# Locally connected convolution, nearest-neighbour graph attention and normalisation over image batches

A Trainium2 kernel in raw Bass, and a series of changes to it. Each change is traced through the code, then its result is given.

The kernel runs in phases that pass their results through DRAM tensors: input normalisation, a convolution with its own weights at each position, feature preparation, neighbour attention and output normalisation. In `convolve`, TensorE turns each weight block into PSUM tensor `w_ps`, ScalarE copies it to `w_turned`, TensorE multiplies it with `windows` into `conv_ps`, and VectorE moves the result to `conv_sb`. In `prepare`, groups of four images alternate between two buffer halves indexed by `par`: GpSimd loads them, VectorE and ScalarE compute, TensorE builds the table, and the results are stored from the SP queue. Within a phase the engines are ordered against each other by counting semaphores, several of which start with a credit, so that the first trips find their slots free.

## The inputs

The reference program's inputs, by name, type and shape:

~~~text
x: float32 [32, 32, 56, 56]
L0_conv_weight: float32 [32, 3136, 288]
L0_conv_bias: float32 [32, 3136]
L1_conv_W_emb: float32 [32, 32]
L1_conv_b_emb: float32 [32]
L1_conv_W_att: float32 [64, 1]
L1_conv_b_att: float32 [1]
L1_conv_W_conv: float32 [64, 32]
L1_conv_b_conv: float32 [32]
L1_conv_gamma: float32 [32]
L1_conv_beta: float32 [32]
~~~

## The kernel

This version passes the check below. Parts that the changes do not touch are left out, as marked.

~~~python
from contextlib import ExitStack
import concourse.bass as bass
from concourse import mybir
FP32 = mybir.dt.float32
U32 = mybir.dt.uint32
ALU = mybir.AluOpType
ACT = mybir.ActivationFunctionType
AX = mybir.AxisListType
BATCH, C, H, W = 32, 32, 56, 56
N = H * W
K = 3
IN_DIM = C * K * K
NEIGHBOURS = 16
P = 128
PER = P // C
GROUPS = BATCH // PER
HP, WP = H + 2, W + 2
EPS = 1e-5
CH = 448
NCH = N // CH
QN = N // PER
QH = H // PER
ROWLEN = C + 2
TCOLS = 112
TSTEP = N // TCOLS
def gate(engine, sem, value, passed):
    engine.wait_ge(sem, value)
    engine.sem_inc(passed, 1)
def normalise_input(nc, x, xg):
    x_rows = x.rearrange("b c h w -> (b c) (h w)")
    with ExitStack() as stack:
        enter = stack.enter_context
        x_in = enter(nc.sbuf_tensor("x_in", [P, 2, N], FP32))
        padded = enter(nc.sbuf_tensor("padded", [P, 2, H, WP], FP32))
        stats = enter(nc.sbuf_tensor("stats", [P, 2, NCH, 6], FP32))
        moments = enter(nc.sbuf_tensor("moments", [P, 2, 2], FP32))
        std = enter(nc.sbuf_tensor("std", [P, 2], FP32))
        scale = enter(nc.sbuf_tensor("scale", [P, 2], FP32))
        shift = enter(nc.sbuf_tensor("shift", [P, 2], FP32))
        eps = enter(nc.sbuf_tensor("eps", [P, 1], FP32))
        zero_row = enter(nc.sbuf_tensor("zero_row", [C, BATCH * WP], FP32))
        x_loaded0 = enter(nc.semaphore("n0_x_loaded0"))
        x_loaded1 = enter(nc.semaphore("n0_x_loaded1"))
        cleared = enter(nc.semaphore("n0_cleared"))
        chain = enter(nc.semaphore("n0_chain"))
        moments_ready = enter(nc.semaphore("n0_moments_ready"))
        std_ready = enter(nc.semaphore("n0_std_ready"))
        coef_ready = enter(nc.semaphore("n0_coef_ready"))
        normed = enter(nc.semaphore("n0_normed"))
        border_stored = enter(nc.semaphore("n0_border"))
        stored0 = enter(nc.semaphore("n0_stored0"))
        stored1 = enter(nc.semaphore("n0_stored1"))
# ... lines 53 to 56 left out
        @block.gpsimd
        def _(pool):
            with pool.Fori(0, GROUPS // 2) as i:
                for par in range(2):
                    g = i * 2 + par
                    pool.wait_ge(normed, g + 1)
                    pool.dma_start(x_in[:, par, :], x_rows[bass.ds(g * P, P), :]).then_inc(x_loaded[par], 16)
        @block.vector
        def _(dve):
            nc.vector.memset(padded[:], 0.0).then_inc(cleared, 1)
            nc.vector.memset(eps[:], EPS).then_inc(cleared, 1)
            nc.vector.memset(zero_row[:], 0.0).then_inc(cleared, 1)
            with dve.Fori(0, GROUPS // 2) as i:
                for par in range(2):
                    g = i * 2 + par
                    dve.wait_ge(x_loaded[par], 16 * i + 16)
                    for c in range(NCH):
                        nc.vector.bn_stats(stats[:, par, c, :], x_in[:, par, c * CH:(c + 1) * CH]).then_inc(chain, 1)
                    dve.wait_ge(chain, NCH)
                    nc.vector.bn_aggr(moments[:, par, :], stats[:, par, :, :].rearrange("p a b -> p (a b)")).then_inc(moments_ready, 1)
                    dve.wait_ge(std_ready, g + 1)
                    nc.vector.reciprocal(scale[:, par:par + 1], std[:, par:par + 1]).then_inc(chain, 1)
                    dve.wait_ge(chain, NCH + 1)
                    nc.vector.scalar_tensor_tensor(shift[:, par:par + 1], moments[:, par, 0:1], -1.0, scale[:, par:par + 1],
                                                   ALU.mult, ALU.mult).then_inc(coef_ready, 1)
                    dve.sem_clear(chain)
        @block.scalar
        def _(act):
            act.sem_inc(normed, x_free_credit)
            act.wait_ge(cleared, 3)
            with act.Fori(0, GROUPS // 2) as i:
                for par in range(2):
                    g = i * 2 + par
                    act.wait_ge(moments_ready, g + 1)
                    nc.scalar.activation(std[:, par:par + 1], moments[:, par, 1:2], ACT.Sqrt, bias=eps[:, 0:1]).then_inc(std_ready, 1)
                    act.wait_ge(coef_ready, g + 1)
                    act.wait_ge(stored[par], 16 * PER * (i + 1))
                    nc.scalar.activation(padded[:, par, :, 1:1 + W], x_in[:, par, :].rearrange("p (h w) -> p h w", w=W),
                                         ACT.Identity, bias=shift[:, par:par + 1], scale=scale[:, par:par + 1]).then_inc(normed, 1)
        @block.sync
        def _(sp):
            for par in range(2):
                sp.sem_inc(stored[par], 16 * PER)
            sp.wait_ge(cleared, 3)
            sp.dma_start(xg[:, 0, :, :].rearrange("c b w -> c (b w)"), zero_row[:, :]).then_inc(border_stored, 16)
            sp.dma_start(xg[:, HP - 1, :, :].rearrange("c b w -> c (b w)"), zero_row[:, :]).then_inc(border_stored, 16)
            with sp.Fori(0, GROUPS // 2) as i:
                for par in range(2):
                    g = i * 2 + par
                    sp.wait_ge(normed, g + 1 + x_free_credit)
                    for j in range(PER):
                        sp.dma_start(xg[:, 1:1 + H, bass.ds(g * PER + j, 1), :].rearrange("c h b w -> c h (b w)"),
                                       padded[C * j:C * (j + 1), par, :, :]).then_inc(stored[par], 16)
            sp.wait_ge(border_stored, 32)
            for par in range(2):
                sp.wait_ge(stored[par], 16 * PER * (GROUPS // 2 + 1))
def convolve(nc, weight, xg, conv):
    SLOTS = 4
    CHUNKS = W // (2 * SLOTS)
    KC = K * C
    with ExitStack() as stack:
        enter = stack.enter_context
        windows = enter(nc.sbuf_tensor("windows", [KC, 2, PER, BATCH * WP], FP32))
        w_in = enter(nc.sbuf_tensor("w_in", [P, 2, SLOTS, IN_DIM], FP32))
        w_turned = enter(nc.sbuf_tensor("w_turned", [KC, 4, K * P], FP32))
        conv_sb = enter(nc.sbuf_tensor("conv_sb", [P, BATCH, QN], FP32))
        ident = enter(nc.sbuf_tensor("ident_c", [P, P], FP32))
        w_ps = enter(nc.psum_tensor("w_ps", [P, 2, 512], FP32))
        conv_ps = enter(nc.psum_tensor("conv_ps", [P, 2, SLOTS, P], FP32))
        ident_ready = enter(nc.semaphore("c_ident"))
        win0 = enter(nc.semaphore("c_win0"))
        win1 = enter(nc.semaphore("c_win1"))
        w0 = enter(nc.semaphore("c_w0"))
        w1 = enter(nc.semaphore("c_w1"))
        turned = enter(nc.semaphore("c_turned"))
        wt_ready = enter(nc.semaphore("c_wt_ready"))
        multiplied = enter(nc.semaphore("c_multiplied"))
        copied = enter(nc.semaphore("c_copied"))
        out_stored = enter(nc.semaphore("c_out"))
        passed = enter(nc.semaphore("c_passed"))
        block = enter(nc.Block())
        win_loaded, w_loaded = [win0, win1], [w0, w1]
        xg_rows = xg.rearrange("c h b w -> c h (b w)")
        weight_rows = weight.rearrange("o p i -> o (p i)")
        TURN_FREE, WT_FREE, MUL_FREE, COPY_FREE = 2 * SLOTS, 2, 2 * W, 2
        def each_half(engine, body):
            with engine.Fori(0, QH // 2) as t:
                for r in range(2):
                    row = t * 2 + r
                    body(row, None, None, r, None)
                    with engine.Fori(0, CHUNKS) as j:
                        for u in range(2):
                            body(row, (row * CHUNKS + j) * (2 * SLOTS) + u * SLOTS, j, r, u)
        @block.sync
        def _(sp):
            def body(row, before, j, r, u):
                if u is None:
                    sp.wait_ge(multiplied, row * W + W)
                    for k in range(K):
                        sp.dma_start(windows[k:KC:K, r, :, :],
                                     xg_rows[:, bass.ds(row + k, PER, QH), :]).then_inc(win_loaded[r], 16)
                    return
                sp.wait_ge(turned, before + SLOTS)
                for q in range(PER):
                    at = (row * W + j * (2 * SLOTS) + (u * SLOTS + q * QN)) * IN_DIM
                    sp.dma_start(w_in[C * q:C * (q + 1), u, :, :].rearrange("o s i -> o (s i)"),
                                 weight_rows[:, bass.ds(at, SLOTS * IN_DIM)]).then_inc(w_loaded[u], 16)
            each_half(sp, body)
            for q in range(PER):
                sp.wait_ge(copied, QN // SLOTS + COPY_FREE)
                sp.dma_start(conv[:, :, q * QN:(q + 1) * QN].rearrange("b c n -> c b n"),
                             conv_sb[C * q:C * (q + 1), :, :]).then_inc(out_stored, 16)
            sp.wait_ge(out_stored, 16 * PER)
        @block.gpsimd
        def _(pool):
            nc.gpsimd.memset(ident[:], 0.0).then_inc(ident_ready, 1)
            pool.wait_ge(ident_ready, 1)
            nc.gpsimd.affine_select(out=ident[:], in_=ident[:], compare_op=ALU.not_equal, fill=1.0, base=0,
                                    pattern=[[-1, P]], channel_multiplier=1).then_inc(ident_ready, 1)
        @block.tensor
        def _(pe):
            pe.sem_inc(turned, TURN_FREE)
            pe.sem_inc(multiplied, MUL_FREE)
            pe.wait_ge(ident_ready, 2)
            def turn(before, s, u):
                pe.wait_ge(wt_ready, before + (s + 1))
                for k in range(K):
                    last = nc.tensor.transpose(w_ps[0:KC, s % 2, k * P:(k + 1) * P], w_in[:, u, s, k::K], ident[:])
                last.then_inc(turned, 1)
            def body(row, before, j, r, u):
                if u is None:
                    gate(pe, win_loaded[r], (row - r) * (8 * K) + 16 * K, passed)
                    return
                pe.wait_ge(w_loaded[u], (row * CHUNKS + j) * (16 * PER) + 16 * PER)
                turn(before, 0, u)
                pe.wait_ge(copied, (row * CHUNKS + j) * 2 + (u + 1))
                for s in range(SLOTS):
                    if s + 1 < SLOTS:
                        turn(before, s + 1, u)
                    pe.wait_ge(wt_ready, before + (s + 1 + WT_FREE))
                    for k in range(K):
                        x_k = windows[:, r, :, :].rearrange("p q (b w) -> p q b w", w=WP)[:, :, :, bass.ds(j * (2 * SLOTS) + (u * SLOTS + s + k), 1)]
                        last = nc.tensor.matmul(conv_ps[:, u, s, :], w_turned[:, s, k * P:(k + 1) * P], x_k,
                                                start=k == 0, stop=k == K - 1)
                    last.then_inc(multiplied, 1)
            each_half(pe, body)
        @block.scalar
        def _(act):
            act.sem_inc(wt_ready, WT_FREE)
            def body(row, before, j, r, u):
                if u is None:
                    return
                for s in range(SLOTS):
                    act.wait_ge(turned, before + (s + 1 + TURN_FREE))
                    act.wait_ge(multiplied, before + (s - SLOTS + 1 + MUL_FREE))
                    nc.scalar.activation(w_turned[:, s, :], w_ps[0:KC, s % 2, 0:K * P], ACT.Copy).then_inc(wt_ready, 1)
            each_half(act, body)
        @block.vector
        def _(dve):
            dve.sem_inc(copied, COPY_FREE)
            def body(row, before, j, r, u):
                if u is None:
                    return
                dve.wait_ge(multiplied, before + (SLOTS + MUL_FREE))
                for q in range(PER):
                    rows = slice(C * q, C * (q + 1))
                    last = nc.vector.tensor_copy(
                        conv_sb[rows, :, bass.ds(row * W + (j * (2 * SLOTS) + u * SLOTS), SLOTS)],
                        conv_ps[rows, u, :, C * q:C * q + BATCH].rearrange("p s b -> p b s"))
                last.then_inc(copied, 1)
            each_half(dve, body)
def prepare(nc, x, conv, bias, W_emb, W_att, feat, unit, base, half_sq, table):
    conv_rows, base_rows = conv.rearrange("b c n -> (b c) n"), base.rearrange("b c n -> (b c) n")
    x_rows = x.rearrange("b c h w -> (b c) (h w)")
    TBANK = 3
    TBANKS = -(-TSTEP // TBANK)
    TRING = 4
    TW = PER * ROWLEN
    STORES = 2 + 3 * PER
    with ExitStack() as stack:
        enter = stack.enter_context
        x1_sb = enter(nc.sbuf_tensor("x1_sb", [P, 2, N], FP32))
        x_sb = enter(nc.sbuf_tensor("x_sb", [P, 2, N], FP32))
        feat_sb = enter(nc.sbuf_tensor("feat_sb", [P, 2, N], FP32))
        unit_sb = enter(nc.sbuf_tensor("unit_sb", [P, 2, N], FP32))
        squares = enter(nc.sbuf_tensor("squares", [P, N], FP32))
        bias_sb = enter(nc.sbuf_tensor("bias_sb", [P, N], FP32))
        table_sb = enter(nc.sbuf_tensor("table_sb", [TCOLS, 2, PER, TSTEP, ROWLEN], FP32))
        half_sb = enter(nc.sbuf_tensor("half_sb", [PER, N], FP32))
        stats = enter(nc.sbuf_tensor("stats_p", [P, NCH, 6], FP32))
        small = enter(nc.sbuf_tensor("small", [P, 2, 8], FP32))
        eps = enter(nc.sbuf_tensor("eps_p", [P, 1], FP32))
        halves = enter(nc.sbuf_tensor("halves", [P, PER], FP32))
        to_table = enter(nc.sbuf_tensor("to_table", [P, PER, ROWLEN], FP32))
        w_emb_t = enter(nc.sbuf_tensor("w_emb_t", [C, PER, C], FP32))
        w_att = enter(nc.sbuf_tensor("w_att", [C, 2], FP32))
        half_ps = enter(nc.psum_tensor("half_ps", [P, 4, 512], FP32))
        table_ps = enter(nc.psum_tensor("table_ps", [P, TRING, 512], FP32))
        const_loaded = enter(nc.semaphore("p_const"))
        cleared = enter(nc.semaphore("p_cleared"))
        shares_made = enter(nc.semaphore("p_shares"))
        const_ready = enter(nc.semaphore("p_ready"))
        chain = enter(nc.semaphore("p_chain"))
        chain_act = enter(nc.semaphore("p_chain_act"))
        loaded0 = enter(nc.semaphore("p_loaded0"))
        loaded1 = enter(nc.semaphore("p_loaded1"))
        stored0 = enter(nc.semaphore("p_stored0"))
        stored1 = enter(nc.semaphore("p_stored1"))
        moments_ready = enter(nc.semaphore("p_moments"))
        std_ready = enter(nc.semaphore("p_std"))
        coef_ready = enter(nc.semaphore("p_coef"))
        feat_ready = enter(nc.semaphore("p_feat"))
        norm_ready = enter(nc.semaphore("p_norm"))
        rnorm_ready = enter(nc.semaphore("p_rnorm"))
        unit_ready = enter(nc.semaphore("p_unit"))
        squares_ready = enter(nc.semaphore("p_squares"))
        base_ready = enter(nc.semaphore("p_base"))
        half_made = enter(nc.semaphore("p_half_made"))
        half_ready = enter(nc.semaphore("p_half"))
        table_made = enter(nc.semaphore("p_table_made"))
        table_ready = enter(nc.semaphore("p_table"))
# ... lines 278 to 280 left out
        def col(par, i):
            return small[:, par, i:i + 1]
        @block.sync
        def _(sp):
# ... lines 285 to 292 left out
            with sp.Fori(0, GROUPS // 2) as i:
                for par in range(2):
                    g = i * 2 + par
                    sp.wait_ge(feat_ready, g + 1)
                    for b in range(PER):
                        sp.dma_start(feat[:, bass.ds((g * PER + b) * N, N)], feat_sb[C * b:C * (b + 1), par, :]).then_inc(stored[par], 16)
                    sp.wait_ge(base_ready, g + 1)
                    sp.dma_start(base_rows[bass.ds(g * P, P), :], x_sb[:, par, :]).then_inc(stored[par], 16)
                    sp.wait_ge(unit_ready, g + 1)
                    for b in range(PER):
# ... lines 303 to 312 left out
        def _(dve):
# ... lines 314 to 328 left out
            with dve.Fori(0, GROUPS // 2) as i:
                for par in range(2):
                    g = i * 2 + par
                    dve.wait_ge(loaded[par], i * 32 + 32)
                    x1_g = x1_sb[:, par, :]
                    nc.vector.tensor_tensor(x1_g, x1_g, x_sb[:, par, :], ALU.add).then_inc(chain, 1)
                    dve.wait_ge(chain, 1)
                    nc.vector.tensor_tensor(x1_g, x1_g, bias_sb[:, :], ALU.add).then_inc(chain, 1)
                    dve.wait_ge(chain, 2)
                    for c in range(NCH):
                        nc.vector.bn_stats(stats[:, c, :], x1_g[:, c * CH:(c + 1) * CH]).then_inc(chain, 1)
                    dve.wait_ge(chain, 2 + NCH)
                    nc.vector.bn_aggr(small[:, par, mean:var + 1], stats[:].rearrange("p a b -> p (a b)")).then_inc(moments_ready, 1)
                    dve.wait_ge(std_ready, g + 1)
                    nc.vector.reciprocal(col(par, scale), col(par, std)).then_inc(chain, 1)
                    dve.wait_ge(chain, 3 + NCH)
                    nc.vector.scalar_tensor_tensor(col(par, shift), col(par, mean), -1.0, col(par, scale),
                                                   ALU.mult, ALU.mult).then_inc(coef_ready, 1)
                    dve.wait_ge(norm_ready, g + 1)
                    nc.vector.tensor_scalar_max(col(par, rnorm), col(par, norm), 1e-12).then_inc(chain, 1)
                    dve.wait_ge(chain, 4 + NCH)
                    nc.vector.reciprocal(col(par, rnorm), col(par, rnorm)).then_inc(rnorm_ready, 1)
# ... lines 351 to 359 left out
        def _(act):
            act.wait_ge(const_ready, 1)
            with act.Fori(0, GROUPS // 2) as i:
                for par in range(2):
# ... lines 364 to 367 left out
                    nc.scalar.activation(feat_sb[:, par, :], x1_sb[:, par, :], ACT.Identity, bias=col(par, shift),
                                         scale=col(par, scale)).then_inc(feat_ready, 1)
                    act.wait_ge(half_made, g * NCH + 1)
                    act.wait_ge(feat_ready, g + 1)
                    nc.scalar.activation(squares[:, :], feat_sb[:, par, :], ACT.Square,
                                         accum_out=col(par, sumsq)).then_inc(chain_act, 1)
# ... lines 374 to 384 left out
                    for c0, n in ((0, 4), (4, 3)):
                        act.wait_ge(half_made, g * NCH + (c0 + n + 1))
                        nc.scalar.activation(half_sb[:, c0 * CH:(c0 + n) * CH].rearrange("p (a b) -> p a b", b=CH),
                                             half_ps[0:PER, 0:n, 0:CH], ACT.Copy).then_inc(half_ready, 1)
                    act.sem_clear(chain_act)
        @block.tensor
        def _(pe):
            pe.wait_ge(const_loaded, 16 * (2 * PER + 2))
            nc.tensor.matmul(half_ps[:, 0, 0:2], w_emb_t[:].rearrange("k b c -> k (b c)"), w_att[:], start=True, stop=True).then_inc(shares_made, 1)
            pe.sem_inc(half_made, 1)
            pe.wait_ge(const_ready, 1)
            with pe.Fori(0, GROUPS // 2) as i:
                for par in range(2):
                    g = i * 2 + par
                    pe.wait_ge(feat_ready, g + 1)
                    for t in range(TBANKS):
                        if t >= TRING:
                            pe.wait_ge(table_ready, g * TBANKS + (t - TRING + 2))
                        else:
                            pe.wait_ge(table_ready, g * TBANKS + 1)
                        for k in range(t * TBANK, min((t + 1) * TBANK, TSTEP)):
                            at = (k - t * TBANK) * TW
                            last = nc.tensor.matmul(table_ps[0:TCOLS, t % TRING, at:at + TW],
                                                    feat_sb[:, par, k::TSTEP], to_table[:].rearrange("p b c -> p (b c)"),
                                                    start=True, stop=True)
                        last.then_inc(table_made, 1)
                    pe.wait_ge(squares_ready, g + 1)
                    for c in range(NCH):
                        pe.wait_ge(half_ready, g * 2 + (1 if c < 4 else 2))
                        nc.tensor.matmul(half_ps[0:PER, c % 4, 0:CH], halves[:], squares[:, c * CH:(c + 1) * CH],
                                         start=True, stop=True).then_inc(half_made, 1)
        @block.gpsimd
        def _(pool):
            pool.sem_inc(half_ready, 1)
            pool.sem_inc(table_ready, 1)
            pool.wait_ge(cleared, 1)
            nc.gpsimd.affine_select(out=to_table[:, :, 0:C], in_=to_table[:, :, 0:C], compare_op=ALU.not_equal, fill=1.0,
                                    base=0, pattern=[[-C, PER], [-1, C]], channel_multiplier=1).then_inc(cleared, 1)
            with pool.Fori(0, GROUPS // 2) as i:
                for par in range(2):
                    g = i * 2 + par
                    pool.wait_ge(stored[par], (i + 1) * (16 * STORES))
                    pool.dma_start(x1_sb[:, par, :], conv_rows[bass.ds(g * P, P), :]).then_inc(loaded[par], 16)
                    pool.dma_start(x_sb[:, par, :], x_rows[bass.ds(g * P, P), :]).then_inc(loaded[par], 16)
                    pool.wait_ge(feat_ready, g + 1)
                    nc.gpsimd.tensor_tensor(x_sb[:, par, :], x1_sb[:, par, :], feat_sb[:, par, :], ALU.add).then_inc(base_ready, 1)
TILES = PER * N // P
HALF_TILES = TILES // 2
TAIL = N % P
FULL = N // P
ROW_LAG = 1
ATT_LAG = 3
EXP_LAG = 4
TURN_LAG = 4
PEEL = 4
Y_STEPS = 2 * NCH
# ... lines 441 to 470 left out
def begun(g, k, lag):
    return not (isinstance(g, int) and isinstance(k, int) and g * TILES + k < lag)
def earlier(k, lag):
    return k - lag + TILES if isinstance(k, int) and k < lag else k - lag
def attend(nc, feat, unit, half_sq, table, W_emb, b_emb, W_att, b_att, W_conv, b_conv, y):
    BANK = 512
    BANKS = [(c, min(BANK, N - c)) for c in range(0, N, BANK)]
    NB = len(BANKS)
    LAST = NB * BANK
    KD = C + 2
    F0 = 64
    LOADS = 4
    COLS = PER * N
    H8 = NEIGHBOURS // 2
    PART = 224
    PARTS = N // PART
    PASSED = NEIGHBOURS
    FLAG = LAST + BANK - 1
    NEVER = -3.0e38
    ALL = GROUPS * TILES
    OWN_LAG = 2
    with ExitStack() as stack:
        enter = stack.enter_context
        queries = enter(nc.sbuf_tensor("queries", [KD, 2, P], FP32))
        points = enter(nc.sbuf_tensor("points", [KD, COLS], FP32))
        hidden = enter(nc.sbuf_tensor("hidden", [F0 + C, COLS], FP32))
        scores = enter(nc.sbuf_tensor("scores", [P, 2, N], FP32))
        found = enter(nc.sbuf_tensor("found", [P, PARTS, H8], FP32))
        rest = enter(nc.sbuf_tensor("rest", [P, PARTS * H8], FP32))
        best = enter(nc.sbuf_tensor("best", [P, NEIGHBOURS + 1], FP32))
        doubt = enter(nc.sbuf_tensor("doubt", [P, 2], FP32))
        ones = enter(nc.sbuf_tensor("ones", [P, 1], FP32))
        doubts = enter(nc.sbuf_tensor("doubts", [1, 1], U32))
        place = enter(nc.sbuf_tensor("place", [P, NEIGHBOURS], U32))
        placed = enter(nc.sbuf_tensor("placed", [P, NEIGHBOURS], FP32))
        swap = enter(nc.sbuf_tensor("swap", [P, NEIGHBOURS], FP32))
        own_place = enter(nc.sbuf_tensor("own_place", [P, TILES], FP32))
        own_number = enter(nc.sbuf_tensor("own_number", [P, TILES], U32))
        row = enter(nc.sbuf_tensor("row", [P, 2, NEIGHBOURS], U32))
        batch_row = enter(nc.sbuf_tensor("batch_row", [P, TILES], FP32))
        near = enter(nc.sbuf_tensor("near", [P, 2, NEIGHBOURS, ROWLEN], FP32))
        own = enter(nc.sbuf_tensor("own", [P, TILES, ROWLEN], FP32))
        logit = enter(nc.sbuf_tensor("logit", [P, 2, 2, NEIGHBOURS], FP32))
        top = enter(nc.sbuf_tensor("top", [P, 1], FP32))
        expd = enter(nc.sbuf_tensor("expd", [P, 2, NEIGHBOURS], FP32))
        total = enter(nc.sbuf_tensor("total", [P, 2], FP32))
        inverse = enter(nc.sbuf_tensor("inverse", [P, 1], FP32))
        attn = enter(nc.sbuf_tensor("attn", [P, NEIGHBOURS], FP32))
        weighted = enter(nc.sbuf_tensor("weighted", [P, NEIGHBOURS, C], FP32))
        summed = enter(nc.sbuf_tensor("summed", [P, 2, C], FP32))
        y_sb = enter(nc.sbuf_tensor("y_sb", [C, 2 * N], FP32))
        ident = enter(nc.sbuf_tensor("ident_a", [P, P], FP32))
        emb_bias = enter(nc.sbuf_tensor("emb_bias", [C + 1, 1], FP32))
        spread = enter(nc.sbuf_tensor("spread", [C + 1, P], FP32))
        att_own = enter(nc.sbuf_tensor("att_own", [C + 1, 1], FP32))
        att_other = enter(nc.sbuf_tensor("att_other", [C + 1, 1], FP32))
        att_bias = enter(nc.sbuf_tensor("att_bias", [P, 1], FP32))
        to_y = enter(nc.sbuf_tensor("to_y", [F0 + C, C], FP32))
        ps = enter(nc.psum_tensor("psum", [P, 8 * BANK], FP32))
        cleared = enter(nc.semaphore("a_cleared"))
        const_loaded = enter(nc.semaphore("a_const"))
        spread_ready = enter(nc.semaphore("a_spread"))
        bias_made = enter(nc.semaphore("a_bias"))
        const_ready = enter(nc.semaphore("a_ready"))
        ident_ready = enter(nc.semaphore("a_ident"))
        half0_loaded = enter(nc.semaphore("a_half0"))
        half1_loaded = enter(nc.semaphore("a_half1"))
        scored = enter(nc.semaphore("a_scored"))
        scores_in = enter(nc.semaphore("a_scores_in"))
        staged0 = enter(nc.semaphore("a_staged0"))
        staged1 = enter(nc.semaphore("a_staged1"))
        scores_free = enter(nc.semaphore("a_scores_free"))
        doubt_ready = enter(nc.semaphore("a_doubt"))
        doubts_made = enter(nc.semaphore("a_doubts_made"))
        doubts_in = enter(nc.semaphore("a_doubts_in"))
        own_in = enter(nc.semaphore("a_own_in"))
        numbered = enter(nc.semaphore("a_numbered"))
        rows_ready = enter(nc.semaphore("a_rows_ready"))
        near_free = enter(nc.semaphore("a_near_free"))
        pool_passed = enter(nc.semaphore("a_pool_passed"))
        pe_passed = enter(nc.semaphore("a_pe_passed"))
        dve_passed = enter(nc.semaphore("a_dve_passed"))
        near0a = enter(nc.semaphore("a_near0a"))
        near0b = enter(nc.semaphore("a_near0b"))
        near1a = enter(nc.semaphore("a_near1a"))
        near1b = enter(nc.semaphore("a_near1b"))
        logits_ready = enter(nc.semaphore("a_logits"))
        exp_ready = enter(nc.semaphore("a_exp"))
        summed_ready = enter(nc.semaphore("a_summed"))
        sums_turned = enter(nc.semaphore("a_turned"))
        sums_in = enter(nc.semaphore("a_sums_in"))
        y_made = enter(nc.semaphore("a_y_made"))
        y_in = enter(nc.semaphore("a_y_in"))
        y_stored0 = enter(nc.semaphore("a_y_stored0"))
        y_stored1 = enter(nc.semaphore("a_y_stored1"))
        chain = enter(nc.semaphore("a_chain"))
# ... lines 567 to 569 left out
        STAGE_FREE, SCORES_FREE, BANKS_FREE, NEAR_FREE, SUMMED_FREE, SUMS_FREE, Y_FREE = 2 * NB, 2, NB, 2, 2, 4, 1
        YG = PER * NCH
# ... lines 572 to 593 left out
            def body(g, k, par, pair, batch, y_step):
                tile = g * TILES + k
                sp.wait_ge(scored, tile * NB + (STAGE_FREE - NB))
                sp.dma_start(queries[0:C, par, :], unit[:, bass.ds(tile * P, P)]).then_inc(staged[par], 16)
                sp.dma_start(queries[C + 1:C + 2, par, :], half_sq_row[:, bass.ds(tile * P, P)]).then_inc(staged[par], 16)
# ... lines 599 to 605 left out
        @block.gpsimd
        def _(pool):
            nc.gpsimd.iota(own_number[:], [[P, TILES]], base=0, channel_multiplier=1).then_inc(numbered, 1)
            pool.wait_ge(cleared, 9)
            nc.gpsimd.affine_select(out=ident[:], in_=ident[:], compare_op=ALU.not_equal, fill=1.0, base=0,
                                    pattern=[[-1, P]], channel_multiplier=1).then_inc(ident_ready, 1)
            with pool.Fori(0, GROUPS * TILES // 2) as i:
                for par in range(2):
                    tile = i * 2 + par
                    pool.wait_ge(near_free, tile + 1)
                    gate(pool, rows_ready, tile + 1, pool_passed)
                    for j in range(1, NEIGHBOURS):
                        pool.indirect_dma_start(near[:, par, j, :], None, table[:, :],
                                                bass.IndirectOffsetOnAxis(ap=row[:, par, j:j + 1], axis=0)).then_inc(near_in[par][j // H8], 16)
        @block.tensor
        def _(pe):
# ... lines 622 to 625 left out
            nc.tensor.matmul(ps[:, 0:1], spread[:], att_own[:], start=True, stop=False)
            nc.tensor.matmul(ps[:, 0:1], spread[:], att_other[:], start=False, stop=True).then_inc(bias_made, 1)
            pe.wait_ge(const_ready, 1)
            pe.wait_ge(ident_ready, 1)
            def add_doubts(tile):
                gate(pe, doubt_ready, tile + 1, pe_passed)
                gate(pe, sums_in, tile + (SUMS_FREE - TURN_LAG + 1), pe_passed)
                for i in range(2):
                    last = nc.tensor.matmul(ps[0:1, FLAG:FLAG + 1], ones[:], doubt[:, i:i + 1], start=i == 0, stop=i == 1)
                last.then_inc(doubts_made, 1)
                gate(pe, doubts_in, tile + 1, pe_passed)
            def turn(tile, par):
                pe.wait_ge(summed_ready, tile + 1)
                pe.wait_ge(sums_in, tile + SUMS_FREE)
                nc.tensor.transpose(ps[0:C, LAST:LAST + P], summed[:, par, :], ident[:]).then_inc(sums_turned, 1)
            def convolve_1x1(g, half, c):
                at = c * CH + half * 2 * N
                nc.tensor.matmul(ps[0:C, LAST:LAST + CH], to_y[:], hidden[:, bass.ds(at, CH)], start=True, stop=True).then_inc(y_made, 1)
            def body(g, k, par, pair, batch, y_step):
                tile = g * TILES + k
                if isinstance(k, int) and k in (0, HALF_TILES):
                    gate(pe, half_loaded[k // HALF_TILES], g * (16 * LOADS) + 16 * LOADS, pe_passed)
                pe.wait_ge(staged[par], (g * (TILES // 2) + pair) * 32 + 32)
                parts = [(0, P, batch)] if isinstance(batch, int) else [(0, TAIL, batch[0]), (TAIL, P - TAIL, batch[1])]
                for c, (at, width) in enumerate(BANKS):
                    gate(pe, scores_in, tile * NB + (c + 1), pe_passed)
                    for r0, rows, b in parts:
                        last = nc.tensor.matmul(ps[r0:r0 + rows, at:at + width], queries[:, par, r0:r0 + rows],
                                                points[:, b * N + at:b * N + at + width], start=True, stop=True)
                    last.then_inc(scored, 1)
                if y_step is not None:
                    y_g, y_half, c = y_step
                    gate(pe, y_in, y_g * YG + c + (y_half * Y_STEPS + Y_FREE), pe_passed)
                if begun(g, k, 1):
                    add_doubts(tile - 1)
                if begun(g, k, TURN_LAG):
                    turn(tile - TURN_LAG, (par + TURN_LAG) % 2)
                if y_step is not None and not isinstance(c, int):
                    gate(pe, sums_in, tile + (SUMS_FREE - TURN_LAG + 1), pe_passed)
                    convolve_1x1(y_g, y_half, c)
# ... lines 666 to 674 left out
        def _(act):
# ... lines 676 to 680 left out
            act.wait_ge(bias_made, 1)
            nc.scalar.activation(att_bias[:], ps[:, 0:1], ACT.Copy).then_inc(const_ready, 1)
            def copy_doubts(tile):
                act.wait_ge(doubts_made, tile + 1)
                nc.scalar.activation(doubts[:], ps[0:1, FLAG:FLAG + 1], ACT.Copy).then_inc(doubts_in, 1)
            def copy_own(tile, k, par):
                act.wait_ge(near_free, tile + 1)
                nc.scalar.activation(near[:, par, 0:1, :], own[:, bass.ds(k, 1), :], ACT.Copy).then_inc(own_in, 1)
            def exponentiate(tile, par):
                act.wait_ge(logits_ready, tile + 1)
                nc.scalar.activation(expd[:, par, :], logit[:, par, 1, :], ACT.Exp,
                                     accum_out=total[:, par:par + 1]).then_inc(exp_ready, 1)
            def finish(tile, k):
                act.wait_ge(sums_turned, tile + (1 + SUMMED_FREE))
                nc.scalar.activation(hidden[F0:F0 + C, bass.ds(k * P, P)], ps[0:C, LAST:LAST + P],
                                     ACT.Copy).then_inc(sums_in, 1)
            def copy_y(g, half, c):
                for b in range(2):
                    act.wait_ge(y_stored[b], g * 32 + (half + 1) * 16)
                act.wait_ge(y_made, g * YG + c + (half * Y_STEPS + 1 + YG))
                nc.scalar.activation(y_sb[:, bass.ds(c * CH, CH)], ps[0:C, LAST:LAST + CH], ACT.Copy).then_inc(y_in, 1)
            def store_y(g, half):
                for b in range(2):
# ... lines 704 to 706 left out
            def body(g, k, par, pair, batch, y_step):
                tile = g * TILES + k
                if begun(g, k, EXP_LAG):
                    exponentiate(tile - EXP_LAG, (par + EXP_LAG) % 2)
                act.wait_ge(scores_free, tile + (SCORES_FREE - 1))
                for c, (at, width) in enumerate(BANKS):
                    act.wait_ge(scored, tile * NB + (c + 1 + STAGE_FREE))
                    nc.scalar.activation(scores[:, par, at:at + width], ps[:, at:at + width], ACT.Copy).then_inc(scores_in, 1)
                if begun(g, k, 1):
                    copy_doubts(tile - 1)
                if begun(g, k, TURN_LAG):
                    finish(tile - TURN_LAG, earlier(k, TURN_LAG))
                if begun(g, k, OWN_LAG):
                    copy_own(tile - OWN_LAG, earlier(k, OWN_LAG), par)
                if y_step is not None and not isinstance(y_step[2], int):
                    copy_y(*y_step)
# ... lines 723 to 741 left out
        def _(dve):
# ... lines 743 to 787 left out
            def rows_out(n, k, par):
                dve.wait_ge(chain, n)
                nc.vector.scalar_tensor_tensor(row[:, par, :], placed[:], batch_row[:, bass.ds(k, 1)], swap[:],
                                               ALU.add, ALU.add).then_inc(rows_ready, 1)
            def await_near(par, pair):
                for part, count in zip(near_in[par], (H8 - 1, H8)):
# ... lines 794 to 819 left out
            def sums_out(n, tile, par):
                dve.wait_ge(chain, n)
                dve.sem_inc(near_free, 1)
                dve.wait_ge(sums_turned, tile + (SUMMED_FREE - 1))
                nc.vector.tensor_reduce(summed[:, par, :], weighted[:].rearrange("p k c -> p c k"), AX.X, ALU.add).then_inc(summed_ready, 1)
            def body(g, k, par, pair, batch, y_step):
                tile = g * TILES + k
# ... lines 827 to 913 left out
def normalise_output(nc, y, base, gamma, beta, out):
# ... lines 915 to 917 left out
    with ExitStack() as stack:
        enter = stack.enter_context
        y_all = enter(nc.sbuf_tensor("y_all", [P, GROUPS, N], FP32))
        base_sb = enter(nc.sbuf_tensor("base_sb", [P, 4, N], FP32))
        stats = enter(nc.sbuf_tensor("stats_o", [P, GROUPS * NCH, 6], FP32))
        moments = enter(nc.sbuf_tensor("moments_o", [P, 2], FP32))
        small = enter(nc.sbuf_tensor("small_o", [P, 8], FP32))
        affine = enter(nc.sbuf_tensor("affine", [P, 2], FP32))
        average = enter(nc.sbuf_tensor("average", [P, P], FP32))
        average_ps = enter(nc.psum_tensor("average_ps", [P, 2], FP32))
        cleared = enter(nc.semaphore("o_cleared"))
        const_loaded = enter(nc.semaphore("o_const"))
        average_ready = enter(nc.semaphore("o_average"))
        chain = enter(nc.semaphore("o_chain"))
        averaged = enter(nc.semaphore("o_averaged"))
        std_ready = enter(nc.semaphore("o_std"))
        coef_ready = enter(nc.semaphore("o_coef"))
        relu_ready = enter(nc.semaphore("o_relu"))
        added = enter(nc.semaphore("o_added"))
        y_loaded = [enter(nc.semaphore(f"o_y{g}")) for g in range(GROUPS)]
        base_loaded = [enter(nc.semaphore(f"o_b{g}")) for g in range(GROUPS)]
        stored = [enter(nc.semaphore(f"o_s{g}")) for g in range(GROUPS)]
        block = enter(nc.Block())
        mean, second, dev, std, scale, shift, eps, var = range(8)
        def col(i):
            return small[:, i:i + 1]
        @block.sync
        def _(sp):
            for b in range(PER):
                for i, src in enumerate((gamma, beta)):
                    sp.dma_start(affine[C * b:C * (b + 1), i:i + 1], src.rearrange("(c o) -> c o", o=1)).then_inc(const_loaded, 16)
            for g in range(GROUPS):
                sp.dma_start(y_all[:, g, :], y_rows[g * P:(g + 1) * P, :]).then_inc(y_loaded[g], 16)
            for g in range(GROUPS):
                if g >= 4:
                    sp.wait_ge(stored[g - 4], 16)
                sp.dma_start(base_sb[:, g % 4, :], base_rows[g * P:(g + 1) * P, :]).then_inc(base_loaded[g], 16)
        @block.gpsimd
        def _(pool):
            nc.gpsimd.memset(average[:], 0.0).then_inc(average_ready, 1)
            for n, d in enumerate(range(1 - PER, PER)):
                pool.wait_ge(average_ready, n + 1)
                nc.gpsimd.affine_select(out=average[:], in_=average[:], compare_op=ALU.not_equal, fill=1.0 / PER,
                                        base=C * d, pattern=[[-1, P]], channel_multiplier=1).then_inc(average_ready, 1)
            for g in range(GROUPS):
                pool.wait_ge(added, g + 1)
                pool.dma_start(out_rows[g * P:(g + 1) * P, :], y_all[:, g, :]).then_inc(stored[g], 16)
            for g in range(GROUPS):
                pool.wait_ge(stored[g], 16)
# ... lines 967 to 1003 left out
        def _(pe):
            pe.wait_ge(average_ready, 2 * PER)
            pe.wait_ge(cleared, 1)
            nc.tensor.matmul(average_ps[:, 0:1], average[:], moments[:, 0:1], start=True, stop=True).then_inc(averaged, 1)
            pe.wait_ge(cleared, 2)
            nc.tensor.matmul(average_ps[:, 1:2], average[:], col(second), start=True, stop=True).then_inc(averaged, 1)
        @block.scalar
        def _(act):
            act.wait_ge(cleared, 3)
            nc.scalar.activation(col(std), col(var), ACT.Sqrt, bias=col(eps)).then_inc(std_ready, 1)
            act.wait_ge(coef_ready, 1)
            for g in range(GROUPS):
                nc.scalar.activation(y_all[:, g, :], y_all[:, g, :], ACT.Relu, bias=col(shift), scale=col(scale)).then_inc(relu_ready, 1)
def build(nc, x, weight, bias, W_emb, b_emb, W_att, b_att, W_conv, b_conv, gamma, beta, out):
    xg = nc.dram_tensor("xg", [C, HP, BATCH, WP], FP32).ap()
    conv, base, y = (nc.dram_tensor(name, [BATCH, C, N], FP32).ap() for name in ("conv", "base", "y"))
    feat, unit = (nc.dram_tensor(name, [C, BATCH * N], FP32).ap() for name in ("feat", "unit"))
    half_sq = nc.dram_tensor("half_sq", [BATCH * N], FP32).ap()
    table = nc.dram_tensor("table", [BATCH * N, ROWLEN], FP32).ap()
# ... lines 1023 to 1027 left out
_INS = ["x", "L0_conv_weight", "L0_conv_bias", "L1_conv_W_emb", "L1_conv_b_emb", "L1_conv_W_att", "L1_conv_b_att",
        "L1_conv_W_conv", "L1_conv_b_conv", "L1_conv_gamma", "L1_conv_beta"]
_OUTS = [((BATCH, C, H, W), "float32")]
def kernel(**inputs):
# ... lines 1032 to 1037 left out
    for name in _INS:
        a = _np.ascontiguousarray(inputs[name])
        arrays[f"in_{name}_dram"] = a
        args.append(nc.dram_tensor(f"in_{name}_dram", a.shape, _mybir.dt.from_np(a.dtype), kind="ExternalInput").ap())
    for i, (shape, dtype) in enumerate(_OUTS):
        dt = _mybir.dt.from_np(_np.dtype(dtype))
        args.append(nc.dram_tensor(f"out_{i}_dram", shape, dt, kind="ExternalOutput").ap())
# ... lines 1045 to 1048 left out
~~~

## The check

Each version is built for the chip and then run in the instruction-level simulator with its race detector on. The run must end, and the outputs must be finite and agree with the reference within bounds. A version can fail by a data race (a PSUM bank conflict among them), a semaphore race, a deadlock, NaN or inf, wrong values, a read of memory that it has not written, or a refusal by the build. The simulator fills memory that was never written with NaN and refuses most reads of bytes that still belong to an earlier tile.

## Change 1, to the kernel above

This one passes the check and is taken as given; a later change starts from it.

~~~diff
--- before.py
+++ after.py
@@ -121,7 +121,7 @@
         w_turned = enter(nc.sbuf_tensor("w_turned", [KC, 4, K * P], FP32))
         conv_sb = enter(nc.sbuf_tensor("conv_sb", [P, BATCH, QN], FP32))
         ident = enter(nc.sbuf_tensor("ident_c", [P, P], FP32))
-        w_ps = enter(nc.psum_tensor("w_ps", [P, 2, 512], FP32))
+        w_ps = enter(nc.psum_tensor("w_ps", [P, SLOTS, 512], FP32))
         conv_ps = enter(nc.psum_tensor("conv_ps", [P, 2, SLOTS, P], FP32))
         ident_ready = enter(nc.semaphore("c_ident"))
         win0 = enter(nc.semaphore("c_win0"))
~~~

## Change 2, on top of change 1

~~~diff
--- before.py
+++ after.py
@@ -112,6 +112,7 @@
                 sp.wait_ge(stored[par], 16 * PER * (GROUPS // 2 + 1))
 def convolve(nc, weight, xg, conv):
     SLOTS = 4
+    AHEAD = 2
     CHUNKS = W // (2 * SLOTS)
     KC = K * C
     with ExitStack() as stack:
@@ -138,7 +139,7 @@
         win_loaded, w_loaded = [win0, win1], [w0, w1]
         xg_rows = xg.rearrange("c h b w -> c h (b w)")
         weight_rows = weight.rearrange("o p i -> o (p i)")
-        TURN_FREE, WT_FREE, MUL_FREE, COPY_FREE = 2 * SLOTS, 2, 2 * W, 2
+        TURN_FREE, WT_FREE, MUL_FREE, COPY_FREE = 2 * SLOTS, SLOTS, 2 * W, 2
         def each_half(engine, body):
             with engine.Fori(0, QH // 2) as t:
                 for r in range(2):
@@ -181,7 +182,7 @@
             def turn(before, s, u):
                 pe.wait_ge(wt_ready, before + (s + 1))
                 for k in range(K):
-                    last = nc.tensor.transpose(w_ps[0:KC, s % 2, k * P:(k + 1) * P], w_in[:, u, s, k::K], ident[:])
+                    last = nc.tensor.transpose(w_ps[0:KC, s, k * P:(k + 1) * P], w_in[:, u, s, k::K], ident[:])
                 last.then_inc(turned, 1)
             def body(row, before, j, r, u):
                 if u is None:
@@ -209,7 +210,7 @@
                 for s in range(SLOTS):
                     act.wait_ge(turned, before + (s + 1 + TURN_FREE))
                     act.wait_ge(multiplied, before + (s - SLOTS + 1 + MUL_FREE))
-                    nc.scalar.activation(w_turned[:, s, :], w_ps[0:KC, s % 2, 0:K * P], ACT.Copy).then_inc(wt_ready, 1)
+                    nc.scalar.activation(w_turned[:, s, :], w_ps[0:KC, s, 0:K * P], ACT.Copy).then_inc(wt_ready, 1)
             each_half(act, body)
         @block.vector
         def _(dve):
@@ -344,6 +345,8 @@
                     dve.wait_ge(chain, 3 + NCH)
                     nc.vector.scalar_tensor_tensor(col(par, shift), col(par, mean), -1.0, col(par, scale),
                                                    ALU.mult, ALU.mult).then_inc(coef_ready, 1)
+                    dve.wait_ge(feat_ready, g + 1)
+                    nc.vector.tensor_tensor(x_sb[:, par, :], x1_g, feat_sb[:, par, :], ALU.add).then_inc(base_ready, 1)
                     dve.wait_ge(norm_ready, g + 1)
                     nc.vector.tensor_scalar_max(col(par, rnorm), col(par, norm), 1e-12).then_inc(chain, 1)
                     dve.wait_ge(chain, 4 + NCH)
@@ -426,8 +429,6 @@
                     pool.wait_ge(stored[par], (i + 1) * (16 * STORES))
                     pool.dma_start(x1_sb[:, par, :], conv_rows[bass.ds(g * P, P), :]).then_inc(loaded[par], 16)
                     pool.dma_start(x_sb[:, par, :], x_rows[bass.ds(g * P, P), :]).then_inc(loaded[par], 16)
-                    pool.wait_ge(feat_ready, g + 1)
-                    nc.gpsimd.tensor_tensor(x_sb[:, par, :], x1_sb[:, par, :], feat_sb[:, par, :], ALU.add).then_inc(base_ready, 1)
 TILES = PER * N // P
 HALF_TILES = TILES // 2
 TAIL = N % P
~~~

The change gives each `s` its own `w_ps` slot with `WT_FREE` equal to `SLOTS`, defines `AHEAD`, and moves the `base_ready` add from GpSimd to VectorE. Two things are to be checked: whether the `wt_ready` waits in `turn` and before the matmuls name the right copy, and whether `x1_sb` and `x_sb` are reloaded only after VectorE's add and the stores have finished with them.

Let n be `before + s`. ScalarE starts `wt_ready` at `WT_FREE`, now 4, and adds one per copy. `turn` waits for n + 1, so copies through n − 4 are done. Slot `s` recurs every four turns, so copy n − 4 is its previous reader. Before the matmuls, `before + (s + 1 + WT_FREE)` is n + 5, which needs n + 1 copies, copy n included. `turn` and the copy both index `s`, and no line reads `AHEAD`.

VectorE's add follows `coef_ready`, waits for `feat_ready` at g + 1, and reads an `x1_g` settled by `dve.wait_ge(chain, 2)`. It is now the only poster of `base_ready`, once per group, so SP's wait at g + 1 means this group's add has finished. The store to `base_rows` then adds 16 to `stored[par]`. GpSimd's reload of that half waits on `stored[par]`, with a threshold rising by `16 * STORES` = 224 per trip, fourteen stores with this one among them. The add and the store thus both precede the loads into `x1_sb` and `x_sb`.

Verdict: it passes the check.

Result: the version passed the check.

## Change 3, on top of change 2

~~~diff
--- before.py
+++ after.py
@@ -182,18 +182,19 @@
             def turn(before, s, u):
                 pe.wait_ge(wt_ready, before + (s + 1))
                 for k in range(K):
-                    last = nc.tensor.transpose(w_ps[0:KC, s, k * P:(k + 1) * P], w_in[:, u, s, k::K], ident[:])
+                    last = nc.tensor.transpose(w_ps[0:KC, s % 2, k * P:(k + 1) * P], w_in[:, u, s, k::K], ident[:])
                 last.then_inc(turned, 1)
             def body(row, before, j, r, u):
                 if u is None:
                     gate(pe, win_loaded[r], (row - r) * (8 * K) + 16 * K, passed)
                     return
                 pe.wait_ge(w_loaded[u], (row * CHUNKS + j) * (16 * PER) + 16 * PER)
-                turn(before, 0, u)
+                for s in range(AHEAD):
+                    turn(before, s, u)
                 pe.wait_ge(copied, (row * CHUNKS + j) * 2 + (u + 1))
                 for s in range(SLOTS):
-                    if s + 1 < SLOTS:
-                        turn(before, s + 1, u)
+                    if s + AHEAD < SLOTS:
+                        turn(before, s + AHEAD, u)
                     pe.wait_ge(wt_ready, before + (s + 1 + WT_FREE))
                     for k in range(K):
                         x_k = windows[:, r, :, :].rearrange("p q (b w) -> p q b w", w=WP)[:, :, :, bass.ds(j * (2 * SLOTS) + (u * SLOTS + s + k), 1)]
~~~

The change makes TensorE turn `AHEAD` slots before the matmuls and has `turn` write `w_ps` at `s % 2`. Two things are to be checked: whether the ScalarE copy into `w_turned[:, s, :]` reads the `w_ps` slot that `turn` wrote for that `s`, and whether the `wt_ready` wait in `turn` covers the copy of the slot's previous contents.

`turn` writes slots 0, 1, 0, 1 for `s` = 0 to 3, while ScalarE reads `w_ps[0:KC, s, 0:K * P]`, slots 0, 1, 2, 3. They agree for `s` of 0 and 1. For `s` of 2 and 3 ScalarE would read slots that nothing has written. ScalarE issues its copies in order of `s`, so copy 0 is reached before that fault.

In the first chunk TensorE issues turns 0 and 1, passes the `copied` wait on its credit, and at `s` = 0 issues turn 2 into slot 0. Turn 2 waits for `wt_ready` at 3, and the credit `WT_FREE` is already 4, so it goes without any copy done. Copy 0, which reads slot 0, waits for `turned` at 9, the credit of 8 and turn 0, and for `multiplied` at 109, which the credit of 112 meets. Nothing orders turn 2's write against copy 0's read of the same bank and partitions. The Trainium skill's page "PSUM — Partial Sum Buffer" says that the hardware does not arbitrate such a pair: it raises a collision error, and reads return wrong data.

Verdict: it fails with a data race.

Result: the version failed with a data race.

~~~text
PsumBankConflict: PSUM bank conflict (core 0): Activation READ(w_ps) and the earlier PE WRITE(w_ps) both use PSUM bank 0, partitions 0-31, and nothing orders them: the earlier instruction is PE instruction #9 and engine Activation is only synchronized with PE instructions through #3. Two engines may not access one 2048-byte PSUM bank within the same 32-partition quadrant at the same time, reads included and whether or not their bytes overlap (here partitions 0-95 on PE and 0-95 on Activation): the bank is one single-ported RAM per partition and the hardware does not arbitrate. On trn2 the NEFF runs to completion and NRT reports TRAINIUM_NC_ERROR_TYPE_PSUM_COLLISION (NRT_EXEC_COMPLETED_WITH_ERR, code 1004), a colliding read can return corrupted data and a colliding Activation or DVE write is mostly dropped; measured for every pairing of a PE write, an Activation read or write and a DVE read or write in one block, clean across quadrants and across banks. Order the two with a semaphore wait, or put them on different banks. (neuron-cc's scheduler fences such pairs, in a pass concourse does not run; Tile serializes the accesses to each PSUM bank.)
[cut]
~~~

## Change 4, on top of change 2

~~~diff
--- before.py
+++ after.py
@@ -189,11 +189,12 @@
                     gate(pe, win_loaded[r], (row - r) * (8 * K) + 16 * K, passed)
                     return
                 pe.wait_ge(w_loaded[u], (row * CHUNKS + j) * (16 * PER) + 16 * PER)
-                turn(before, 0, u)
+                for s in range(AHEAD):
+                    turn(before, s, u)
                 pe.wait_ge(copied, (row * CHUNKS + j) * 2 + (u + 1))
                 for s in range(SLOTS):
-                    if s + 1 < SLOTS:
-                        turn(before, s + 1, u)
+                    if s + AHEAD < SLOTS:
+                        turn(before, s + AHEAD, u)
                     pe.wait_ge(wt_ready, before + (s + 1 + WT_FREE))
                     for k in range(K):
                         x_k = windows[:, r, :, :].rearrange("p q (b w) -> p q b w", w=WP)[:, :, :, bass.ds(j * (2 * SLOTS) + (u * SLOTS + s + k), 1)]
~~~

The change makes TensorE issue `AHEAD` calls of `turn` before the `copied` wait and then keep that lead over the matmuls. Two things are to be checked: whether the `wt_ready` wait in `turn` covers the last ScalarE copy out of `w_ps` slot `s`, and whether no `turn` waits for a copy that itself needs a `multiplied` increment from a matmul issued later.

Let n be `before + s`. `turn` waits for `wt_ready` at n + 1, and the credit is 4, so n − 3 copies have finished, the last being copy n − 4. `turn` and the copy both use slot `s` of four, so copy n − 4 is the last reader of the slot that turn n overwrites. In the first chunk the four waits ask for 1 to 4, which the credit meets on unused slots. All four turns follow the `w_loaded[u]` wait, and turns leave `conv_ps` alone, so passing turn 1 ahead of the `copied` wait is safe.

TensorE's order per chunk is turns 0, 1, 2, matmul 0, turn 3, matmuls 1, 2, 3. Matmul n − 4, in the previous chunk, already waited for (n − 4) + 5 = n + 1, so after the first chunk turn n never waits afresh. Matmul n needs copy n, which needs turn n and matmul n − 4. Both are issued earlier, and the Trainium skill's page "TensorE: Matmul & The Clock Gate" has matmuls complete in program order. No wait points at a later instruction.

Verdict: it passes the check.

Result: the version passed the check.
